# A change to a kernel

A Trainium2 kernel in raw Bass. Each change is traced through the code before it is run; then its result is given, and at the end why.

## The inputs

From the reference program:

~~~python
kernel_name = 'mk_decoder_postln_d4_seqx_r8_ed93b0'
~~~

The reference program's inputs, by name, type and shape:

~~~text
x: float32 [4, 512, 128]
ctx_768: float32 [4, 77, 96]
L0_attn_Wq: float32 [128, 128]
L0_attn_gq: float32 [128]
L0_attn_bq: float32 [128]
L0_attn_Wk: float32 [128, 128]
L0_attn_gk: float32 [128]
L0_attn_bk: float32 [128]
L0_attn_Wv: float32 [128, 128]
L0_attn_gv: float32 [128]
L0_attn_bv: float32 [128]
L0_attn_Wp: float32 [128, 128]
L0_attn_bp: float32 [128]
L0_xattn_Wq: float32 [128, 128]
L0_xattn_bq: float32 [128]
L0_xattn_Wkv: float32 [256, 96]
L0_xattn_bkv: float32 [256]
L0_xattn_Wo: float32 [128, 128]
L0_xattn_bo: float32 [128]
L0_ffn_ln1_weight: float32 [128]
L0_ffn_ln1_bias: float32 [128]
L0_ffn_ln2_weight: float32 [128]
L0_ffn_ln2_bias: float32 [128]
L0_ffn_qkv_weight: float32 [192, 128]
L0_ffn_proj_weight: float32 [128, 128]
L0_ffn_router_weight: float32 [8, 128]
L0_ffn_moe_w1: float32 [8, 128, 256]
L0_ffn_moe_w2: float32 [8, 256, 128]
L1_attn_Win: float32 [128, 128]
L1_attn_b_in: float32 [128]
L1_attn_Wg: float32 [128, 128]
L1_attn_bg: float32 [128]
L1_attn_Wout: float32 [128, 128]
L1_attn_bout: float32 [128]
L1_attn_convw: float32 [128, 3]
L1_attn_convb: float32 [128]
L1_attn_A: float32 [128, 16]
L1_attn_Wb: float32 [128, 16]
L1_attn_bb: float32 [16]
L1_attn_Wc: float32 [128, 16]
L1_attn_bc: float32 [16]
L1_attn_Wdt: float32 [128, 128]
L1_attn_bdt: float32 [128]
L1_xattn_Wq: float32 [128, 128]
L1_xattn_bq: float32 [128]
L1_xattn_Wk: float32 [96, 128]
L1_xattn_bk: float32 [128]
L1_xattn_Wv: float32 [96, 128]
L1_xattn_bv: float32 [128]
L1_xattn_Wo: float32 [128, 128]
L1_xattn_bo: float32 [128]
L1_ffn_ln1_w: float32 [128]
L1_ffn_ln2_w: float32 [128]
L1_ffn_wq: float32 [128, 128]
L1_ffn_wk: float32 [128, 128]
L1_ffn_wv: float32 [128, 128]
L1_ffn_wo: float32 [128, 128]
L1_ffn_gate_w: float32 [8, 128]
L1_ffn_w1: float32 [8, 256, 128]
L1_ffn_w2: float32 [8, 128, 256]
L1_ffn_w3: float32 [8, 256, 128]
L2_attn_w_qkv: float32 [128, 16, 192]
L2_attn_b_qkv: float32 [16, 192]
L2_attn_w_out: float32 [16, 64, 128]
L2_attn_b_out: float32 [128]
L2_xattn_Wq: float32 [128, 512]
L2_xattn_Wk: float32 [96, 512]
L2_xattn_Wv: float32 [96, 512]
L2_xattn_Wout: float32 [512, 128]
L2_xattn_bout: float32 [128]
L2_ffn_g1: float32 [128]
L2_ffn_g2: float32 [128]
L2_ffn_wq: float32 [128, 128]
L2_ffn_wk: float32 [128, 32]
L2_ffn_wv: float32 [128, 32]
L2_ffn_wo: float32 [128, 128]
L2_ffn_gate: float32 [128, 4]
L2_ffn_w1: float32 [4, 128, 384]
L2_ffn_w2: float32 [4, 384, 128]
L2_ffn_w3: float32 [4, 128, 384]
L3_attn_Wq: float32 [128, 128]
L3_attn_Wk: float32 [128, 128]
L3_attn_Wv: float32 [128, 128]
L3_attn_Wr: float32 [128, 128]
L3_xattn_Wq: float32 [128, 1024]
L3_xattn_Wk: float32 [96, 1024]
L3_xattn_Wv: float32 [96, 1024]
L3_xattn_Wo: float32 [1024, 128]
L3_xattn_bo: float32 [128]
L3_xattn_q_down: float32 [128, 32]
L3_xattn_q_up: float32 [32, 1024]
L3_xattn_q_alpha: float32 [1]
L3_xattn_k_down: float32 [96, 32]
L3_xattn_k_up: float32 [32, 1024]
L3_xattn_k_alpha: float32 [1]
L3_xattn_v_down: float32 [96, 32]
L3_xattn_v_up: float32 [32, 1024]
L3_xattn_v_alpha: float32 [1]
L3_xattn_o_down: float32 [1024, 32]
L3_xattn_o_up: float32 [32, 128]
L3_xattn_o_alpha: float32 [1]
L3_xattn_Wk_ipa: float32 [96, 1024]
L3_xattn_Wv_ipa: float32 [96, 1024]
L3_ffn_router_weight: float32 [16, 128]
L3_ffn_e_bias: float32 [16]
L3_ffn_gate_w: float32 [16, 64, 128]
L3_ffn_up_w: float32 [16, 64, 128]
L3_ffn_down_w: float32 [16, 128, 64]
L3_ffn_sh_gate_w: float32 [128, 128]
L3_ffn_sh_up_w: float32 [128, 128]
L3_ffn_sh_down_w: float32 [128, 128]
~~~

## The kernel

This version passes the check below. Parts that the changes do not touch are left out, as marked.

~~~python
import math
from contextlib import ExitStack, contextmanager
from dataclasses import dataclass
import numpy as np
import concourse.bass as bass
from concourse import mybir
F32 = mybir.dt.float32
BF16 = mybir.dt.bfloat16
ALU = mybir.AluOpType
ACT = mybir.ActivationFunctionType
AX = mybir.AxisListType
FIRST, LAST = 0, 12
B, N, D = 4, 512, 128
TOK = B * N
TILES = TOK // 128
QT = N // 128
CTX, CD = 77, 96
# ... lines 18 to 61 left out
def pieces(stage, a):
# ... lines 63 to 88 left out
    if stage == "L1_ffn":
        return dict(n1w=g("ln1_w").reshape(-1, 1), n2w=g("ln2_w").reshape(-1, 1),
                    wq=g("wq").T, wk=g("wk").T, wv=g("wv").T, wo=g("wo").T, router=g("gate_w").T,
                    w1=kv_cols(g("w1").transpose(0, 2, 1), 256), w3=kv_cols(g("w3").transpose(0, 2, 1), 256),
                    w2=rows_tiled(g("w2").transpose(0, 2, 1).reshape(-1, 128)))
# ... lines 94 to 105 left out
    if stage == "L2_ffn":
        cos, sin = rope_tables(8)
        return dict(n1w=g("g1").reshape(-1, 1), n2w=g("g2").reshape(-1, 1),
                    wq=g("wq"), wqt=half_turn(g("wq"), 8), wk=repeat_heads(g("wk")), wkt=repeat_heads(half_turn(g("wk"), 8)),
                    wv=g("wv"), wo=g("wo"),
                    router=g("gate"), w1=kv_cols(g("w1"), 384), w3=kv_cols(g("w3"), 384),
                    w2=rows_tiled(g("w2").reshape(-1, 128)), cos=cos, sin=sin)
# ... lines 113 to 124 left out
    gate, up = (g(n).reshape(8, 128, 128).transpose(2, 0, 1).reshape(128, 1024) for n in ("gate_w", "up_w"))
    return dict(router=g("router_weight").T, ebias=np.broadcast_to(g("e_bias"), (128, 16)),
                w1=np.concatenate([gate, g("sh_gate_w").T], 1), w3=np.concatenate([up, g("sh_up_w").T], 1),
                w2=np.concatenate([rows_tiled(g("down_w").transpose(0, 2, 1).reshape(1024, 128)), g("sh_down_w").T], 1))
# ... lines 129 to 143 left out
    before = np.broadcast_to((np.arange(16)[None, :] < np.arange(16)[:, None]).astype(np.float32).reshape(1, 256), (128, 256))
# ... lines 145 to 169 left out
def weights(k, i):
    where, tile = k.where[i], k.W[i % 2]
    get = {n: tile[0:r, c:c + w] for n, (r, c, w) in where.items()}
    def ready(eng):
        eng.wait_ge(k.w_loaded[i], 16)
# ... lines 175 to 188 left out
def normalise(k, i, src, dst, eps, rms=False, scale=None, shift=None, store=False, again=None, logits=None):
    nc = k.nc
    w, w_ready = weights(k, i)
    P = k.P
# ... lines 193 to 195 left out
    with ExitStack() as st, phase(k) as (block, s):
        sb = lambda n, *shape: st.enter_context(nc.sbuf_tensor(f"{n}_{k.serial}", [128, *shape], F32))
# ... lines 198 to 200 left out
        mul, add = (sb("mul", TILES), sb("add", TILES)) if again else (k.RS, nmr)
        turned_by_a = (0, 2)
        @block.sync
        def _(sp):
            if store:
                for c in QT_:
                    ts = slice(4 * c, 4 * c + 4)
                    sp.wait_ge(s("norm_v"), 2 * (c + 1))
                    sp.wait_ge(s("norm_a"), 2 * (c + 1))
                    sp.dma_start(k.out[:, ts, :], dst[:, ts, :]).then_inc(k.stored, 16)
                sp.wait_ge(k.stored, 64)
        def turned(eng, c):
            eng.wait_ge(s("turned"), c + 1)
            return k.XT[:, N * c:N * (c + 1)], P[:, c, :]
        @block.vector
        def _(v):
            n = [0]
            def step(ins):
                n[0] += 1
                ins.then_inc(s("small"), 1)
                v.wait_ge(s("small"), n[0])
# ... lines 222 to 230 left out
            def copy(c):
                o, i_ = turned(v, c)
                if scale is not None and shift is not None:
                    v.tensor_scalar(o, i_, w[scale], w[shift], ALU.mult, ALU.add).then_inc(s("xt_v"), 1)
                elif scale is not None:
                    v.tensor_scalar(o, i_, w[scale], None, ALU.mult).then_inc(s("xt_v"), 1)
# ... lines 237 to 267 left out
        def _(a):
            def apply(c):
                for t in on_a:
                    t += 4 * c
                    a.activation(dst[:, t, :], src[:, t, :], ACT.Identity, scale=mul[:, t:t + 1],
                                 bias=0.0 if rms else add[:, t:t + 1]).then_inc(s("norm_a"), 1)
            def copy(c):
                o, i_ = turned(a, c)
                a.activation(o, i_, ACT.Identity, scale=1.0 if scale is None else w[scale],
# ... lines 277 to 286 left out
            if not store and scale is not None:
# ... lines 288 to 297 left out
        def _(pe):
            if store:
                return
            for c in QT_:
                pe.wait_ge(s("norm_v"), 2 * (c + 1))
                pe.wait_ge(s("norm_a"), 2 * (c + 1))
                for t in QT_:
                    last = pe.transpose(P[:, c, 128 * t:128 * (t + 1)], dst[:, 4 * c + t, :], k.ident[:])
                last.then_inc(s("turned"), 1)
            if logits is None:
                return
            stage, width = logits
            wr, ready = weights(k, stage)
            ready(pe)
            for c in QT_:
                pe.wait_ge(s("xt_a" if c in turned_by_a else "xt_v"), c // 2 + 1)
                for t in range(4 * c, 4 * c + 4):
                    pe.matmul(P[:, 7, width * t:width * (t + 1)], k.XT[:, 128 * t:128 * (t + 1)], wr["router"], start=True, stop=True)
def own_rows(k, g, s):
    for t in range(TILES):
        g.tensor_scalar(k.X[:, t, :], k.X[:, t, :], k.MV[:, t, 0:1], k.RS[:, t:t + 1], ALU.subtract, ALU.mult).then_inc(s("x"), 1)
def self_attention(k, i, causal, rope, vrep):
    nc, P = k.nc, k.P
    w, w_ready = weights(k, i)
    PAIRS, ROWS = NH // 2, 8 * len(PARTS)
    ITEMS, GROUPS = B * PAIRS, PAIRS // 2
    VH = NH // vrep
    SC = 8 ** -0.5
# ... lines 326 to 329 left out
    with ExitStack() as st, phase(k) as (block, s):
        sb = lambda n, *sh, dt=F32: st.enter_context(nc.sbuf_tensor(f"s{n}_{k.serial}", [128, *sh], dt))
        QA, KA = sb("qa", 2, PAIRS, N, dt=BF16), sb("ka", 2, PAIRS, N, dt=BF16)
        PT, VA = sb("pt", 3, 2, QT, N), sb("va", 2, QT, VH, 32)
        MB, MF = sb("mb", 2, QT, 128, dt=BF16), sb("mf", 2, QT, 2)
# ... lines 335 to 337 left out
        ZERO, ST = sb("zero", N, dt=BF16), sb("st", QT, 6)
# ... lines 339 to 364 left out
        for _, _, what, which in order:
# ... lines 366 to 371 left out
        def out_parts(eng, x, b):
            eng.wait_ge(s("cut_" + x), b + 1)
            eng.dma_start(scratch[x][128 * b:128 * (b + 1), :], PARTS_OF[:, "kq".index(x)].rearrange("p c n -> p (c n)")).then_inc(s("written_" + x), 16)
        def blank_rows(eng, b):
            eng.wait_ge(s("zero"), 1)
            for j in range(2):
                eng.dma_start(QA[64 * j + ROWS:64 * j + 64, b % 2], ZERO[0:64 - ROWS, :].unsqueeze(1).to_broadcast([64 - ROWS, PAIRS, N])).then_inc(
                    s(f"stack_q{b % 2}" if b else "early_q"), 16)
        def stacked(eng, x, b):
            y = "kq".index(x)
            eng.wait_ge(s("written_" + x), 16 * (b + 1))
            src = scratch[x][128 * b:128 * (b + 1), :].rearrange("(p j d) (c n) -> j c d p n", p=PAIRS, j=2, c=3)
            for first_, last_ in ((0, EARLY), (EARLY, PAIRS)) if b == 0 else ((0, PAIRS),):
                for j in range(2):
                    for c, pair in enumerate(PARTS):
                        eng.dma_start((KA, QA)[y][64 * j + 8 * c:64 * j + 8 * c + 8, b % 2, first_:last_], src[j, pair[1 - y], :, first_:last_]).then_inc(
                            s("early_" + x if b == 0 and first_ == 0 else f"stack_{x}{b % 2}"), 16)
        @block.sync
        def _(sp):
            blank_rows(sp, 0)
            blank_rows(sp, 1)
            out_parts(sp, "k", 0)
            sp.wait_ge(s("keys_ready"), 1)
            stacked(sp, "k", 0)
            for b in range(1, B):
                out_parts(sp, "k", b)
                if b == 1:
                    load_weights(k, i + 1)
                    sp.wait_ge(s("keys_ready"), 2)
                else:
                    sp.wait_ge(s("score_t"), QT * PAIRS * (b - 1))
                    blank_rows(sp, b)
                stacked(sp, "k", b)
                out_parts(sp, "q", b)
                stacked(sp, "q", b)
        @block.tensor
        def _(pe):
            w_ready(pe)
            taken = {"v": 0, "a": 0}
            def bank():
                for ch in "va":
                    if taken[ch]:
                        pe.wait_ge(s("out_" + ch), taken[ch])
# ... lines 415 to 510 left out
            def step(ins):
                own[0] += 1
                ins.then_inc(s("own"), 1)
                v.wait_ge(s("own"), own[0])
# ... lines 515 to 633 left out
        def _(g):
# ... lines 635 to 641 left out
            def step(ins):
                own[0] += 1
                ins.then_inc(s("own_g"), 1)
                g.wait_ge(s("own_g"), own[0])
# ... lines 646 to 657 left out
            def placed(n):
# ... lines 659 to 663 left out
                rows = MB[:, n % 2].rearrange("p t (j r) -> p t j r", j=2)
# ... lines 665 to 683 left out
def l2_attn(k, i):
    nc, P = k.nc, k.P
# ... lines 686 to 688 left out
    SC = 192 ** -0.5
    BANK_S, BANK_T, BANK_O, BANK_Y, BANK_P = 0, 2, 4, 6, 7
    start = [0, 128, 384, 768, 1280]
    with ExitStack() as st, phase(k) as (block, s):
        sb = lambda n, *sh: st.enter_context(nc.sbuf_tensor(f"d_{n}", [128, *sh], F32))
        BT = sb("bt", 4, 2, N)
        E, PT = sb("e", 2, 2, 1280), sb("pt", 2, 2, QT, N)
        QR, KR, RAW, MOVED = sb("qr", 2, N), sb("kr", 2, N), sb("raw", 2, 2, N), sb("moved", 2, 2, N)
        BY_COS, BY_SIN = sb("by_cos", 2, 2, N), sb("by_sin", 2, N)
        VP, OT = sb("vp", 3, QT, 128), sb("ot", 2, N)
        MN, SM, RC, CO = sb("mn", 2, QT, 2), sb("sm", 2, QT, 2), sb("rc", 2, QT, 2), sb("co", 128)
        ST = sb("st", QT, 6)
# ... lines 701 to 709 left out
        def _(sp):
            def distance(n):
                if n >= 4:
                    sp.wait_ge(s("biased"), 2 * QT * (n - 3))
                g = n % PAIRS
                sp.dma_start(BT[:, n % 4, :, :], k.alibi[:, 2 * g:2 * g + 2, :]).then_inc(s(f"bias_{n % 4}"), 16)
            for n in range(4):
                distance(n)
            load_weights(k, i + 1)
            for n in range(ITEMS):
                if 4 <= n + 1 < ITEMS:
                    distance(n + 1)
                for m in range(2):
                    sp.wait_ge(s("raw"), 2 * n + m + 1)
                    if n >= 2:
                        sp.wait_ge(s("by_sin"), 2 * (n - 2) + m + 1)
                    for r in range(4):
                        sp.dma_start(MOVED[32 * r:32 * r + 32, n % 2, m, :], RAW[32 * (r ^ 1):32 * (r ^ 1) + 32, n % 2, m, :]).then_inc(s(f"moved_{n % 2}{m}"), 16)
# ... lines 728 to 838 left out
                v.tensor_tensor(x, x, P[:, BANK_Y, :], ALU.add).then_inc(s("added"), 1)
# ... lines 840 to 904 left out
        def _(g):
            def rope(n, m):
                g.wait_ge(s("by_sin"), 2 * n + m + 1)
                if n >= 2:
                    g.wait_ge(s("score"), QT * (n - 1))
                g.tensor_tensor((QR, KR)[m][:, n % 2, :], BY_COS[:, n % 2, m, :], BY_SIN[:, m, :], ALU.add).then_inc(s("roped"), 1)
            def shares(n, j):
                u = QT - 1 - j
                g.wait_ge(s("recip"), QT * n + j + 1)
                for h in range(2):
                    e = piece(n, h, u)
                    last = g.tensor_tensor(e, e, RC[:, n % 2, u, h:h + 1].to_broadcast([128, 128 * (u + 1)]), ALU.mult)
                last.then_inc(s("shares"), 1)
            for n in range(ITEMS + 3):
                for j in range(QT):
                    if j % 2 == 1 and 0 <= n - 1 < ITEMS:
                        rope(n - 1, j // 2)
                    if j >= 1 and 0 <= n - 2 < ITEMS:
                        shares(n - 2, j - 1)
                    if j == 0 and 0 <= n - 3 < ITEMS:
                        shares(n - 3, QT - 1)
def merge_low_rank(k, i):
    w, w_ready = weights(k, i)
    P = k.P
    with k.nc.sbuf_tensor("al", [128, 4], F32) as al, phase(k) as (block, s):
        @block.tensor
        def _(pe):
            w_ready(pe)
            for c in range(8):
                last = pe.matmul(P[:, c // 4, 128 * (c % 4):128 * (c % 4 + 1)], w["ups"][0:RANK, 128 * c:128 * (c + 1)], w["downs"][0:RANK, :],
                                 start=True, stop=True)
                if c % 4 == 3:
                    last.then_inc(s("product"), 1)
            for n in (1, 2):
                r = slice(RANK * n, RANK * (n + 1))
                for u in range(2):
                    pe.matmul(P[0:CD, 2 * n + u, :], w["downs"][r, 0:CD], w["ups"][r, 512 * u:512 * (u + 1)],
                              start=True, stop=True).then_inc(s("product"), 1)
            for c in range(8):
                last = pe.matmul(P[:, 6 + c // 4, 128 * (c % 4):128 * (c % 4 + 1)], w["odt"][:, 128 * c:128 * (c + 1)], w["ou"],
                                 start=True, stop=True)
                if c % 4 == 3:
                    last.then_inc(s("product"), 1)
        @block.vector
        def _(v):
            w_ready(v)
            v.tensor_scalar(al[:], w["alpha"], 1.0 / RANK, None, ALU.mult).then_inc(s("al"), 1)
            v.wait_ge(s("al"), 1)
            for n in range(8):
                name, rows = (("wqt", 128), ("wk", CD), ("wv", CD), ("wo", 128))[n // 2]
                v.wait_ge(s("product"), n + 1)
                d = w[name][0:rows, 512 * (n % 2):512 * (n % 2 + 1)]
                v.scalar_tensor_tensor(d, P[0:rows, n, :], al[0:rows, n // 2:n // 2 + 1], d, ALU.mult, ALU.add)
@dataclass(frozen=True)
class Context:
# ... lines 960 to 967 left out
    def per(self):
        return 16 // self.heads
    @property
    def units(self):
# ... lines 972 to 978 left out
def context_attention(k, i, c):
    nc, P = k.nc, k.P
    w, w_ready = weights(k, i)
    U, UB, H, SC = c.units, c.in_batch, c.heads, c.dh ** -0.5
# ... lines 983 to 1004 left out
    with ExitStack() as st, phase(k) as (block, s):
        sb = lambda n, *sh: st.enter_context(nc.sbuf_tensor(f"x{n}_{k.serial}", [128, *sh], F32))
        ED = 3 if c.narrow else 2
        E, PT, VP = sb("e", ED, 16, CTX), sb("pt", 2, 10, 128), sb("vp", 2, 10, 128)
        PN = E if c.narrow else sb("pn", ED, 16 * CTX)
        ST = sb("st", c.per, 6)
        MX, SM, RC = (sb(n, 2, len(c.segs), 16) for n in ("mx", "sm", "rc"))
        if c.narrow:
            KT, VT = sb("kt", B * CTX), sb("vt", B * CTX)
            KB, VB, QB = sb("kb", 2, 4, CTX), sb("vb", 2, 16, CTX), sb("qb", 2, N)
        else:
            KT, VT = sb("kt", c.pairs, B * CTX), sb("vt", c.pairs, B * CTX)
# ... lines 1017 to 1019 left out
        outs = ["k"] if c.narrow else [f"k{p}" for p in range(c.pairs)]
        outs += [o.replace("k", "v") for o in outs]
        def turned(e, n):
            t, a, rows, _ = chunks[n]
# ... lines 1024 to 1030 left out
        def _(sp):
            load_weights(k, i + 1)
        @block.tensor
        def _(pe):
            w_ready(pe)
            for n, o in enumerate(outs):
# ... lines 1037 to 1040 left out
                dst = P[:, 4 + n % 4, 0:B * CTX]
# ... lines 1042 to 1077 left out
            def scores(n):
# ... lines 1079 to 1083 left out
                for f in range(2):
                    if n:
                        pe.wait_ge(s("sub"), 2 * (n - 1) + f + 1)
                    for m in (2 * f, 2 * f + 1):
                        t, h0 = n * c.per + 4 * m // H, 4 * m % H
                        if c.narrow:
                            rows = slice(32 * m, 32 * m + 32)
# ... lines 1091 to 1103 left out
            def result(n):
# ... lines 1105 to 1109 left out
                for t in range(c.per):
                    mine = [m for m, ch in enumerate(chunks) if ch[0] == t]
# ... lines 1112 to 1130 left out
        def prepared(eng, n, o):
            kind, p = o[0], int(o[1:] or 0)
            eng.wait_ge(s("prep"), n + 1)
            dst = KT if kind == "k" else VT
            return dst[:] if c.narrow else dst[:, p, :], P[:, 4 + n % 4, 0:B * CTX], w["b" + kind] if c.narrow else None
        @block.scalar
        def _(a):
# ... lines 1138 to 1145 left out
            def keys(b):
# ... lines 1147 to 1154 left out
                else:
                    a.activation(KP[:, b % 2, :].rearrange("p (u j) -> p u j", u=2), P[:, 4:6, 0:4 * CTX], ACT.Copy).then_inc(s("t_free"), 1)
# ... lines 1157 to 1180 left out
            def exponentials(n):
                for f in range(2):
                    a.wait_ge(s("sub"), 2 * n + f + 1)
                    e = E[:, n % ED, 8 * f:8 * f + 8, :].rearrange("p h j -> p (h j)")
                    a.activation(e, e, ACT.Exp, scale=SC).then_inc(s("exp"), 1)
# ... lines 1186 to 1199 left out
        def _(v):
            w_ready(v)
            v.tensor_tensor(k.X[:], k.X[:], w["bo"].unsqueeze(1).to_broadcast([128, TILES, D]), ALU.add).then_inc(s("biased"), 1)
            for n, o in enumerate(outs):
                if n % 2 == 1:
                    d, src, bias = prepared(v, n, o)
                    if bias is None:
                        v.tensor_copy(d, src).then_inc(s("prep_v"), 1)
                    else:
                        v.tensor_scalar(d, src, bias, None, ALU.add).then_inc(s("prep_v"), 1)
# ... lines 1210 to 1231 left out
            def sums(n, f):
                e = E[:, n % ED, 8 * f:8 * f + 8, :]
                v.wait_ge(s("exp"), 2 * n + f + 1)
                for g, (k0, k1) in enumerate(c.segs):
                    v.tensor_reduce(SM[:, n % 2, g, 8 * f:8 * f + 8], e[:, :, k0:k1], AX.X, ALU.add).then_inc(s("sum"), 1)
                ns[0] += len(c.segs)
            def add(n):
# ... lines 1239 to 1242 left out
                v.tensor_tensor(x, x, P[:, 7, 0:128 * c.per], ALU.add).then_inc(s("added"), 1)
                v.wait_ge(s("added"), n + 1)
                row_means(k, v, s, ST, k.X, range(c.per * n, c.per * (n + 1)), c.per * (n + 1))
            for n in range(U + LAG_X):
                if 0 <= n - LAG_X < U:
                    add(n - LAG_X)
                if n < U:
# ... lines 1250 to 1253 left out
                    v.wait_ge(s("sum"), ns[0])
# ... lines 1255 to 1258 left out
        def _(g):
# ... lines 1260 to 1263 left out
            def spread(dst, src, b, c0, n, done):
                heads = w["heads"][:, c0:c0 + n].unsqueeze(2).to_broadcast([128, n, CTX])
                g.tensor_tensor(dst[:, b % 2], src[:, CTX * b:CTX * (b + 1)].unsqueeze(1).to_broadcast([128, n, CTX]), heads, ALU.mult).then_inc(done, 1)
            def build_keys(b):
                if b >= 2:
                    if c.narrow:
                        g.wait_ge(s("s_full"), 2 * UB * (b - 1))
                    else:
                        g.wait_ge(s("t_full"), at[f"keys {b - 2}"] + 1)
                if c.narrow:
                    spread(KB, KT, b, NH, 4, s("built_k"))
                    return
                for f in range(2):
                    last = g.tensor_scalar(KB[:, b % 2, :, CTX * f:CTX * (f + 1)], KT[:, :, CTX * b:CTX * (b + 1)], w["heads"][:, f:f + 1], None, ALU.mult)
                last.then_inc(s("built_k"), 1)
            def build_values(b):
                if b >= 2:
                    g.wait_ge(s("t_full"), at[f"values {b - 2}"] + 1)
                if c.narrow:
                    spread(VB, VT, b, 0, NH, s("built_v"))
                    return
                vt = VT[:, :, CTX * b:CTX * (b + 1)]
                vl = VL[:, b % 2].rearrange("p (u j) -> p u j", j=step)
                for f in range(2):
                    half = w["heads"][:, f:f + 1]
                    g.tensor_scalar(VM[:, b % 2, :, 64 * f:64 * f + 64], vt[:, :, 0:64], half, None, ALU.mult)
                    last = g.tensor_scalar(vl[:, :, LEFT * f:LEFT * (f + 1)], vt[:, :, 64:CTX], half, None, ALU.mult)
                last.then_inc(s("built_v"), 1)
            def shares(n):
                g.wait_ge(s("recip"), n + 1)
                over = lambda m, n_: RC[:, n % 2, m].unsqueeze(2).to_broadcast([128, 16, n_])
                e = E[:, n % ED]
                if c.narrow:
                    g.tensor_tensor(e, e, over(0, CTX), ALU.mult).then_inc(s("shares"), 1)
                    return
                if n >= ED:
                    g.wait_ge(s("t_full"), at[f"turn {n - ED}"] + 1)
                p = PN[:, n % ED]
                g.tensor_tensor(p[:, 0:1024].rearrange("p (h j) -> p h j", j=64), e[:, :, 0:64], over(0, 64), ALU.mult)
                rest = p[:, 1024:].rearrange("p (h j) -> p h j", j=LEFT)
                for m, (k0, k1) in enumerate(c.segs):
                    k0 = max(k0, 64)
                    last = g.tensor_tensor(rest[:, :, k0 - 64:k1 - 64], e[:, :, k0:k1], over(m, k1 - k0), ALU.mult)
                last.then_inc(s("shares"), 1)
            g.wait_ge(s("prep_a"), len(outs) // 2)
            g.wait_ge(s("prep_v"), len(outs) // 2)
            for b in range(2):
                build_keys(b)
                build_values(b)
            for n in range(U):
                if n % UB == 0 and 0 < n // UB < B - 1:
                    build_keys(n // UB + 1)
                shares(n)
                if n % UB == 1 and 0 < n // UB < B - 1:
                    build_values(n // UB + 1)
def l0_attn(k, i):
    nc, P = k.nc, k.P
    w, w_ready = weights(k, i)
    with ExitStack() as st, phase(k) as (block, s):
        sb = lambda n, sh: st.enter_context(nc.sbuf_tensor(n, sh, F32))
        S = [sb(f"l0_{n}", [128, TOK]) for n in "qkv"]
        VT, G, M = sb("l0_vt", [128, TILES, 128]), sb("l0_g", [128, B, 128]), sb("l0_m", [128, B, 128])
        stats, mv, col = sb("l0_st", [128, 3, 4, 6]), sb("l0_mv", [128, 3, 2]), sb("l0_col", [128, 3, 6])
        ST = sb("l0_rows", [128, QT, 6])
        bank0 = (0, 4, 0)
        @block.sync
        def _(sp):
            load_weights(k, i + 1)
        @block.tensor
        def _(pe):
            w_ready(pe)
            for j, n in enumerate(("wq", "wk", "wv")):
                if j == 2:
                    pe.wait_ge(s("sig"), 4)
                for c in range(4):
                    pe.matmul(P[:, bank0[j] + c, :], w[n], k.XT[:, N * c:N * (c + 1)], start=True, stop=True).then_inc(s("proj"), 1)
# ... lines 1340 to 1362 left out
        def _(v):
# ... lines 1364 to 1394 left out
            for b in range(B):
                v.wait_ge(s("y"), b + 1)
                x = k.X[:, QT * b:QT * (b + 1), :].rearrange("p t d -> p (t d)")
                v.tensor_tensor(x, x, P[:, 4 + b, :], ALU.add).then_inc(s("added"), 1)
                v.wait_ge(s("added"), b + 1)
                row_means(k, v, s, ST, k.X, range(QT * b, QT * (b + 1)), QT * (b + 1))
        @block.scalar
        def _(a):
            for j in range(3):
                a.wait_ge(s("inv"), j + 1)
                a.activation(col[:, j, 2:3], col[:, j, 1:2], ACT.Sqrt).then_inc(s("root"), 1)
                a.wait_ge(s("affine"), j + 1)
                for c in range(4):
                    a.activation(S[j][:, N * c:N * (c + 1)], P[:, bank0[j] + c, :], ACT.Sigmoid, scale=col[:, j, 3:4],
                                 bias=col[:, j, 5:6]).then_inc(s("sig"), 1)
            a.activation(k.warm[:], k.ones[0:1, 0:1], ACT.Sqrt)
def l0_ffn_attention(k, i):
    nc, P = k.nc, k.P
# ... lines 1413 to 1415 left out
    with ExitStack() as st, phase(k) as (block, s):
        sb = lambda n, sh: st.enter_context(nc.sbuf_tensor(n, sh, F32))
        QKV = sb("f_qkv", [128, 2, B, 384])
        PR, SC, RD = sb("f_pr", [128, len(pairs), 128]), sb("f_sc", [128, 2, len(pairs), NH]), sb("f_rd", [128, B, NH])
        ST = sb("f_st", [128, QT, 6])
        MX, O, OT = sb("f_mx", [128, B, NH]), sb("f_o", [128, 2, B, 128]), sb("f_ot", [128, 2, N])
        @block.sync
        def _(sp):
            load_weights(k, i + 1)
        @block.tensor
        def _(pe):
            w_ready(pe)
            def qkv(r):
                if r >= 1:
                    pe.wait_ge(s("qkv_copied"), 4 * r)
                for q in range(B):
                    t = QT * q + r
                    pe.matmul(P[:, q, 0:384], k.XT[:, 128 * t:128 * (t + 1)], w["wqkv"], start=True, stop=True).then_inc(s("qkv"), 1)
            qkv(0)
            qkv(1)
            for r in range(QT):
# ... lines 1437 to 1443 left out
                if r >= 1:
                    pe.wait_ge(s("added"), r)
# ... lines 1446 to 1449 left out
        def _(a):
            def copies(r):
                if r >= 2:
                    a.wait_ge(s("o"), r - 1)
                for q in range(B):
                    a.wait_ge(s("qkv"), 4 * r + q + 1)
                    a.activation(QKV[:, r % 2, q, :], P[:, q, 0:384], ACT.Copy).then_inc(s("qkv_copied"), 1)
            def exponentials(r):
                a.wait_ge(s("shifted"), r + 1)
                a.activation(SC[:, r % 2], SC[:, r % 2], ACT.Exp, scale=8 ** -0.5).then_inc(s("exp"), 1)
            def out_turned(r):
                a.wait_ge(s("ot"), r + 1)
                a.activation(OT[:, r % 2, :], P[:, 4, :], ACT.Copy).then_inc(s("ot_copied"), 1)
# ... lines 1463 to 1480 left out
            def step(ins):
                n[0] += 1
                ins.then_inc(s("step"), 1)
                v.wait_ge(s("step"), n[0])
# ... lines 1485 to 1528 left out
                v.tensor_tensor(tiles(k.Hs), tiles(k.X), P[:, 5, :].rearrange("p (q d) -> p q d", d=128), ALU.add).then_inc(s("added"), 1)
# ... lines 1530 to 1543 left out
def l1_attn(k, i):
    nc, P = k.nc, k.P
# ... lines 1546 to 1550 left out
    with ExitStack() as st, phase(k) as (block, s):
        sb = lambda n, *sh: st.enter_context(nc.sbuf_tensor(f"m_{n}", [128, *sh], F32))
        XC, CV, XS, Z = sb("xc", B, N + 2), sb("cv", 2, 2, N), sb("xs", B, N), sb("z", B, N)
        AB, RE, DT, DTX = sb("ab", B, N), sb("re", B, N), sb("dt", B, N), sb("dtx", B, N)
        BE, BX, H, HC = sb("be", 2, N), sb("bx", 2, N), sb("h", 2, N), sb("hc", 2, N)
        YZ, ST = sb("yz", 2, N), sb("st", QT, 6)
# ... lines 1557 to 1561 left out
        def _(sp):
            load_weights(k, i + 1)
        @block.tensor
        def _(pe):
# ... lines 1566 to 1581 left out
            def rows(b):
# ... lines 1583 to 1609 left out
            def out(b):
                pe.wait_ge(s("yz"), b + 1)
                for t in range(QT):
                    last = pe.matmul(P[:, BANK_Y + b % 2, 128 * t:128 * (t + 1)], YZ[:, b % 2, 128 * t:128 * (t + 1)], w["wout"], start=True, stop=True)
                last.then_inc(s("out_full"), 1)
# ... lines 1615 to 1695 left out
        def _(g):
            for e in (0, N + 1):
                last = g.memset(XC[:, :, e:e + 1], 0.0)
            last.then_inc(s("edges"), 1)
            w_ready(g)
            g.tensor_tensor(k.X[:], k.X[:], w["bout"].unsqueeze(1).to_broadcast([128, TILES, D]), ALU.add).then_inc(s("offset"), 1)
            def delta(b):
                g.wait_ge(s("re"), b + 1)
                g.wait_ge(s("ab"), 2 * b + 2)
                g.tensor_tensor(DT[:, b, :], RE[:, b, :], AB[:, b, :], ALU.add).then_inc(s("dt"), 1)
                g.wait_ge(s("dt"), b + 1)
                g.tensor_tensor(DTX[:, b, :], DT[:, b, :], XS[:, b, :], ALU.mult).then_inc(s("dtx"), 1)
            for b in range(B):
                delta(b)
            g.wait_ge(s("dtx"), B)
            for m in range(ALLS):
                g.wait_ge(s("be"), m + 1)
                if m >= 2:
                    g.wait_ge(s("scan"), m - 1)
                g.tensor_tensor(BX[:, m % 2, :], BE[:, m % 2, :], DTX[:, m // NS, :], ALU.mult).then_inc(s("bx"), 1)
        @block.vector
        def _(v):
# ... lines 1718 to 1722 left out
            def step(ins):
                own[0] += 1
                ins.then_inc(s("own"), 1)
                v.wait_ge(s("own"), own[0])
# ... lines 1727 to 1737 left out
            def rows(b):
# ... lines 1739 to 1753 left out
            def out(m):
                v.wait_ge(s("c_full"), m + 1)
                v.wait_ge(s("scan"), m + 1)
                if m >= 2:
                    v.wait_ge(s("summed"), m - 1)
                v.scalar_tensor_tensor(HC[:, m % 2, :], P[:, BANK_C + m % 2, :], w["bc"][:, m % NS:m % NS + 1], H[:, m % 2, :],
                                       ALU.add, ALU.mult).then_inc(s("hc"), 1)
            def gated(b):
# ... lines 1762 to 1765 left out
            def add(b):
# ... lines 1767 to 1769 left out
                v.tensor_tensor(x, x, P[:, BANK_Y + b % 2, :], ALU.add).then_inc(s("added"), 1)
                v.wait_ge(s("added"), b + 1)
# ... lines 1772 to 1791 left out
def l3_attn(k, i):
    nc, P = k.nc, k.P
    w, w_ready = weights(k, i)
    SC = 128 ** -0.5
    with ExitStack() as st, phase(k) as (block, s):
        sb = lambda n, sh: st.enter_context(nc.sbuf_tensor(n, sh, F32))
        PK, E, WT = (sb(f"a_{n}", [128, B, QT, 128]) for n in ("pk", "e", "wt"))
        ST = sb("a_st", [128, QT, 6])
# ... lines 1800 to 1802 left out
        def _(sp):
            load_weights(k, i + 1)
        @block.tensor
        def _(pe):
# ... lines 1807 to 1822 left out
            for b in range(B):
                pe.wait_ge(s("wr"), b + 1)
# ... lines 1825 to 1831 left out
        def _(a):
            for n in range(2 * B):
                a.wait_ge(s("shifted"), n + 1)
                a.activation(E[:, n % B, :, :], E[:, n % B, :, :], ACT.Exp, scale=SC).then_inc(s("exp"), 1)
            a.activation(k.warm[:], k.ones[0:1, 0:1], ACT.Sqrt)
        @block.vector
        def _(v):
            w_ready(v)
            own = [0]
            def step(ins):
                own[0] += 1
                ins.then_inc(s("step"), 1)
                v.wait_ge(s("step"), own[0])
            over = lambda c: c.unsqueeze(2).to_broadcast([128, QT, 128])
            for j in range(2):
                for b in range(B):
# ... lines 1848 to 1858 left out
                    v.tensor_tensor(E[:, b, :, :], x, over(MX[:, j, b, :]), ALU.add).then_inc(s("shifted"), 1)
                for b in range(B):
                    x = P[:, b, :].rearrange("p (t d) -> p t d", d=128) if j == 0 else PK[:, b, :, :]
                    v.wait_ge(s("exp"), B * j + b + 1)
                    step(v.tensor_reduce(SM[:, j, b, :], E[:, b, :, :], AX.X, ALU.add))
                    step(v.reciprocal(SM[:, j, b, :], SM[:, j, b, :]))
                    step(v.tensor_tensor(WT[:, b, :, :], x, over(SM[:, j, b, :]), ALU.mult))
                    v.tensor_tensor(WT[:, b, :, :], WT[:, b, :, :], E[:, b, :, :], ALU.mult).then_inc(s("weighted"), 1)
            for b in range(B):
                v.wait_ge(s("gk"), b + 1)
                step(v.tensor_copy(GK[:, b:b + 1], P[:, b, 128:129]))
                v.tensor_scalar(WR[:, b, :], w["wr"], GK[:, b:b + 1], None, ALU.mult).then_inc(s("wr"), 1)
# ... lines 1871 to 1873 left out
            for b in range(B):
                v.wait_ge(s("y"), b + 1)
                x = k.X[:, QT * b:QT * (b + 1), :].rearrange("p t d -> p (t d)")
                v.tensor_tensor(x, x, P[:, 4 + b, :], ALU.add).then_inc(s("added"), 1)
                v.wait_ge(s("added"), b + 1)
                row_means(k, v, s, ST, k.X, range(QT * b, QT * (b + 1)), QT * (b + 1))
def experts(k, i, units, gated, func, E, mode, ahead, steps, hidden_in=None):
    nc, P = k.nc, k.P
    w, w_ready = weights(k, i)
    U, nb = len(units), len(units[0][0])
    RING, ALL_U = ahead + 1, 4 * len(units)
    n_up, n_out = [0], [0]
# ... lines 1886 to 1891 stand in the diff
        HT, SG, ST = sb("h", RING, nb, N), sb("g", 2, N), sb("st", 4, 6)
# ... lines 1893 to 1898 stand in the diff
        def _(pe):
            w_ready(pe)
            def up(q):
                x = k.XT[:, N * (q // U):N * (q // U + 1)]
                for f, col in enumerate(units[q % U][0]):
                    j = n_up[q] + f
                    if j >= 2:
                        pe.wait_ge(s("act"), j - 1)
                    pe.matmul(P[:, PG + j % 2, :], w["w1"][:, col:col + 128], x, start=True, stop=True).then_inc(s("gate"), 1)
                    if gated:
                        if j >= 2:
                            pe.wait_ge(s("hidden"), j - 1)
                        pe.matmul(P[:, PU + j % 2, :], w["w3"][:, col:col + 128], x, start=True, stop=True).then_inc(s("up"), 1)
            def down(q):
                pe.wait_ge(s("hidden") if gated else s("act"), n_up[q + 1])
# ... lines 1914 to 1920 stand in the diff
                                             start=n == 0, stop=n == len(parts) - 1)
                    last.then_inc(s("y"), 1)
            for q in range(ALL_U + ahead):
                if q < ALL_U:
# ... lines 1925 to 1930 stand in the diff
        @block.scalar
# ... lines 1932 to 1946 stand in the diff
            blocks = [(q, f) for q in range(ALL_U) for f in range(len(units[q % U][0]))]
            own, made = [0], [0]
            def hidden():
                j = made[0]
                q, f = blocks[j]
                made[0] += 1
                slot_free(v, q)
                v.wait_ge(s("act"), j + 1)
                v.wait_ge(s("up"), j + 1)
                v.tensor_tensor(HT[:, q % RING, f, :], SG[:, j % 2, :], P[:, PU + j % 2, :], ALU.mult).then_inc(s("hidden"), 1)
            def step(ins):
                own[0] += 1
                ins.then_inc(s("step"), 1)
                if gated and own[0] % steps == 0 and made[0] < n_up[ahead]:
                    hidden()
                v.wait_ge(s("step"), own[0])
# ... lines 1963 to 1990 left out
                v.tensor_tensor(t2, xj, xi, ALU.is_gt)
                step(v.tensor_tensor(t1, xj, xi, ALU.is_ge))
                step(v.tensor_tensor(t1, t1, earlier, ALU.mult))
                step(v.tensor_tensor(t1, t1, t2, ALU.max))
                step(v.tensor_reduce(out, t1, AX.X, ALU.add))
                step(v.tensor_scalar(out, out, top - 0.5, None, ALU.is_lt))
            def per(c, n=E):
                return c.to_broadcast([128, TILES, n])
            def routed():
                lg = P[:, 7, 0:TILES * E].rearrange("p (t e) -> p t e", e=E)
                if mode == "groups":
                    v.tensor_copy(L[:], lg).then_inc(s("shifted"), 1)
                    v.wait_ge(s("exp"), 1)
                    w_ready(v)
                    step(v.tensor_tensor(L[:], SCO[:], w["ebias"].unsqueeze(1).to_broadcast([128, TILES, E]), ALU.add))
                    x4 = L[:].rearrange("p t (g e) -> p (t g) e", e=4)
                    sel4 = SEL[:].rearrange("p t (g e) -> p (t g) e", e=4)
                    choose(x4, TILES * 4, 4, 2, sel4)
                    step(v.tensor_tensor(sel4, sel4, x4, ALU.mult))
                    step(v.tensor_reduce(GS[:].rearrange("p t g -> p (t g)"), sel4, AX.X, ALU.add))
                    choose(GS[:], TILES, 4, 2, GM[:])
                    step(v.tensor_tensor(x4, x4, GM[:].rearrange("p t g -> p (t g)").unsqueeze(2).to_broadcast([128, TILES * 4, 4]), ALU.mult))
                    choose(L[:], TILES, E, 4, SEL[:])
                    step(v.tensor_tensor(SEL[:], SEL[:], SCO[:], ALU.mult))
                    step(v.tensor_reduce(c1[:, :, 0], SEL[:], AX.X, ALU.add))
# ... lines 2016 to 2022 stand in the diff
                v.wait_ge(s("exp"), 1)
                if mode == "plain":
                    step(v.tensor_reduce(c1[:, :, 0], SCO[:], AX.X, ALU.add))
                    choose(SCO[:], TILES, E, 2, SEL[:])
                    step(v.tensor_tensor(SEL[:], SEL[:], SCO[:], ALU.mult))
                else:
                    v.wait_ge(s("shifted"), 1)
                    choose(L[:], TILES, E, 2, SEL[:])
                    step(v.tensor_tensor(SEL[:], SEL[:], SCO[:], ALU.mult))
                    step(v.tensor_reduce(c1[:, :, 0], SEL[:], AX.X, ALU.add))
                step(v.reciprocal(c2[:], c1[:]))
# ... lines 2034 to 2044 stand in the diff
                        if e is None:
                            last = v.tensor_tensor(x, x, y, ALU.add)
                        else:
# ... lines 2048 to 2054 stand in the diff
                step(v.tensor_tensor(k.X[:], k.X[:], hidden_in[:], ALU.add))
            for q in range(ALL_U + ahead):
                while gated and q < ALL_U and made[0] < n_up[q + 1]:
# ... lines 2058 to 2063 stand in the diff
    return [([128 * (blocks * e + f) for f in range(blocks)],
             [(e, [(f, ALL, w["w2"][:, 128 * (blocks * e + f):128 * (blocks * e + f + 1)]) for f in range(blocks)])]) for e in range(n)]
def l3_units(k, i):
    w, _ = weights(k, i)
    units = [([128 * p], [(2 * p + h, [(0, slice(64 * h, 64 * h + 64), w["w2"][64 * h:64 * h + 64, 128 * p:128 * (p + 1)])]) for h in range(2)])
             for p in range(8)]
    return units + [([1024], [(None, [(0, ALL, w["w2"][:, 1024:1152])])])]
def begin(k, i):
    nc, P = k.nc, k.P
    with phase(k) as (block, s):
        @block.sync
        def _(sp):
            sp.dma_start(k.X[:], k.x_in).then_inc(s("x"), 16)
            load_weights(k, i)
        @block.scalar
        def _(a):
            a.dma_start(k.cst[:], k.const_in).then_inc(s("const"), 16)
            a.dma_start(k.CT[:], k.ctx_in).then_inc(s("ctx"), 16)
            a.wait_ge(s("ctx"), 16)
        @block.gpsimd
        def _(g):
            g.memset(k.ones[:], 1.0)
        @block.tensor
        def _(pe):
            pe.wait_ge(s("x"), 16)
            pe.wait_ge(s("const"), 16)
            for c in range(4):
                for t in range(4):
                    last = pe.transpose(P[:, c, 128 * t:128 * (t + 1)], k.X[:, 4 * c + t, :], k.ident[:])
                last.then_inc(s("turned"), 1)
        @block.vector
        def _(v):
            v.wait_ge(s("const"), 16)
            v.tensor_copy(k.identb[:], k.ident[:])
            for c in range(4):
                v.wait_ge(s("turned"), c + 1)
                v.tensor_copy(k.XT[:, N * c:N * (c + 1)], P[:, c, :])
def build(nc, x, const, ctx, alibi, wd, where, out):
    k = Ctx()
    k.nc, k.x_in, k.const_in, k.ctx_in, k.alibi, k.wd, k.where, k.out, k.serial = nc, x, const, ctx, alibi, wd, where, out, 0
    sb = lambda n, sh, dt=F32: nc.alloc_sbuf_tensor(n, sh, dt)
    k.X, k.XT = sb("X", [128, TILES, D]), sb("XT", [128, TOK])
    k.W = [sb(f"W{n}", [128, max([w.shape[1] for j, w in enumerate(wd) if j % 2 == n])]) for n in range(2)]
    k.CT = sb("CT", [CD, 3, B * CTX])
    k.cst = sb("cst", [128, 529])
    k.ident, k.before = k.cst[:, 0:128], k.cst[:, 256:512].rearrange("p (i j) -> p i j", j=16)
# ... lines 2110 to 2113 left out
    k.P = nc.alloc_psum_tensor("P", [128, 8, 512], F32)
    k.pool, k.phases = [[nc.alloc_semaphore(f"count{j}_{n}") for n in range(40)] for j in range(2)], 0
# ... lines 2116 to 2118 left out
    for i in range(FIRST, LAST):
        with ExitStack() as st:
            if STAGES[i] in ("L0_ffn", "L1_ffn", "L2_ffn"):
                k.Hs = st.enter_context(nc.sbuf_tensor(f"Hs{i}", [128, TILES, D], F32))
            if "ffn" in STAGES[i]:
                k.WE = st.enter_context(nc.sbuf_tensor(f"WE{i}", [128, TILES, 16], F32))
# ... lines 2125 to 2127 left out
def run_stage(k, i, name):
# ... lines 2129 to 2133 left out
    elif name == "L0_ffn":
        with nc.sbuf_tensor("NX0", [128, TILES, D], F32) as nx:
# ... lines 2136 to 2143 left out
    elif name == "L1_ffn":
        with nc.sbuf_tensor("NX1", [128, TILES, D], F32) as nx:
            normalise(k, i, k.X, nx, 1e-5, scale="n1w", again=1e-5)
        self_attention(k, i, causal=False, rope=False, vrep=1)
        with nc.sbuf_tensor("NX2", [128, TILES, D], F32) as nx:
# ... lines 2149 to 2154 left out
    elif name == "L2_ffn":
        eps = 1.1920928955078125e-07
        with nc.sbuf_tensor("NX3", [128, TILES, D], F32) as nx:
            normalise(k, i, k.X, nx, 1e-5, scale="n1w", again=eps)
        self_attention(k, i, causal=True, rope=True, vrep=4)
        with nc.sbuf_tensor("NX4", [128, TILES, D], F32) as nx:
# ... lines 2161 to 2195 left out
~~~

## The check

Each version is built for the chip and then run in the instruction-level simulator with its race detector on. The run must end, and the outputs must be finite and agree with the reference within bounds. A version can fail by a data race, a semaphore race, a deadlock, NaN or inf, wrong values, a read of memory that it has not written, or a refusal by the build. The simulator fills memory that was never written with NaN and refuses most reads of bytes that still belong to an earlier tile. The race detector takes semaphore waits and drains, with what follows from them, as order. Queue order serves between TensorE's matmuls and transposes, except in the row-tile case below; on another engine it does not order a compute instruction's write after an earlier compute instruction's read, whatever the distance. It also counts as data races, when nothing orders them, two engines on one PSUM bank and 32-partition quadrant, reads included; two matmuls from different row tiles of one tiling mode into one bank and quadrant; and two Pool instructions in which different Q7 cores both read or both write the same 16 partitions, the cores being counted from each operand's start partition. A wait on an engine's compute instruction covers its earlier compute instructions. Most reads of SBUF or PSUM bytes last written under another tensor's name are refused, padding included.

## Change 1, to the kernel above

~~~diff
--- before.py
+++ after.py
@@ -1886,6 +1886,10 @@
     for q in range(ALL_U):
         n_up.append(n_up[-1] + len(units[q % U][0]))
         n_out.append(n_out[-1] + len(units[q % U][1]))
+    second = [m == 1 for q in range(ALL_U) for m in range(len(units[q % U][1]))]
+    shared = any(second)
+    def taken(eng, j):
+        eng.wait_ge(s("scaled" if second[j] else "added"), second[:j + 1].count(second[j]))
     k.serial += 1
     with ExitStack() as st, phase(k) as (block, s):
         sb = lambda n, *sh: st.enter_context(nc.sbuf_tensor(f"e_{n}_{k.serial}", [128, *sh], F32))
@@ -1893,6 +1897,7 @@
         L, SCO, SEL = sb("l", TILES, E), sb("sco", TILES, E), sb("sel", TILES, E)
         c1, c2, T1, T2 = sb("c1", TILES, 1), sb("c2", TILES, 1), sb("t1", 1024), sb("t2", 1024)
         GS, GM = sb("gs", TILES, 4), sb("gm", TILES, 4)
+        SUM2, SCALED = (sb("sum2", 2, N), sb("scaled", 2, N)) if shared else (None, None)
         WE = k.WE[:, :, 0:E]
         PG, PU, PY = 0, 2, 4
         @block.tensor
@@ -1914,7 +1919,7 @@
                 for m, (_, parts) in enumerate(units[q % U][1]):
                     j = n_out[q] + m
                     if j >= 2:
-                        pe.wait_ge(s("added"), j - 1)
+                        taken(pe, j - 2)
                     for t in range(4):
                         for n, (blk, rows, w2) in enumerate(parts):
                             last = pe.matmul(P[:, PY + j % 2, 128 * t:128 * (t + 1)], HT[rows, q % RING, blk, 128 * t:128 * (t + 1)], w2,
@@ -1925,6 +1930,9 @@
                     up(q)
                 if q >= ahead:
                     down(q - ahead)
+        per_chunk = sum(second) // 4
+        def sums_before(n):
+            return n - (n + per_chunk - 1) // per_chunk if per_chunk else 0
         def slot_free(eng, q):
             if q >= RING:
                 eng.wait_ge(s("y"), n_out[q - RING + 1])
@@ -1932,15 +1940,30 @@
         def _(a):
             a.wait_ge(s("shifted"), 1)
             a.activation(SCO[:], L[:], ACT.Sigmoid if mode == "groups" else ACT.Exp).then_inc(s("exp"), 1)
-            for q in range(ALL_U):
-                if not gated:
+            def scaled(q):
+                c, j, n = q // U, n_out[q] + 1, second[:n_out[q] + 1].count(True)
+                if q == 0:
+                    a.wait_ge(s("chosen"), 1)
+                a.wait_ge(s("y"), j + 1)
+                if q % U == 0 and c >= 2:
+                    a.wait_ge(s("both"), c - 1)
+                elif q % U and n >= 2:
+                    a.wait_ge(s("sum2"), sums_before(n - 1))
+                for t in range(4):
+                    dst = SUM2[:, c % 2, 128 * t:128 * (t + 1)] if q % U == 0 else SCALED[:, n % 2, 128 * t:128 * (t + 1)]
+                    last = a.activation(dst, P[:, PY + j % 2, 128 * t:128 * (t + 1)], ACT.Copy, scale=k.WE[:, 4 * c + t, units[q % U][1][1][0]:units[q % U][1][1][0] + 1])
+                last.then_inc(s("scaled"), 1)
+            for q in range(ALL_U + ahead):
+                if not gated and q < ALL_U:
                     slot_free(a, q)
-                for f in range(len(units[q % U][0])):
+                for f in range(len(units[q % U][0]) if q < ALL_U else 0):
                     j = n_up[q] + f
                     a.wait_ge(s("gate"), j + 1)
                     if gated and j >= 2:
                         a.wait_ge(s("hidden"), j - 1)
                     a.activation(SG[:, j % 2, :] if gated else HT[:, q % RING, f, :], P[:, PG + j % 2, :], func).then_inc(s("act"), 1)
+                if q >= ahead and len(units[(q - ahead) % U][1]) == 2:
+                    scaled(q - ahead)
             a.activation(k.warm[:], k.ones[0:1, 0:1], ACT.Sqrt)
         @block.vector
         def _(v):
@@ -2016,7 +2039,8 @@
                     step(v.tensor_scalar(c1[:], c1[:], 1e-20, None, ALU.add))
                     step(v.reciprocal(c1[:], c1[:]))
                     step(v.tensor_scalar(c1[:], c1[:], 2.5, None, ALU.mult))
-                    step(v.tensor_tensor(WE, SEL[:], per(c1[:]), ALU.mult))
+                    v.tensor_tensor(WE, SEL[:], per(c1[:]), ALU.mult).then_inc(s("chosen"), 1)
+                    v.wait_ge(s("chosen"), 1)
                     return
                 step(v.tensor_reduce(c1[:, :, 0], lg, AX.X, ALU.max))
                 v.tensor_tensor(L[:], lg, per(c1[:]), ALU.subtract).then_inc(s("shifted"), 1)
@@ -2034,11 +2058,12 @@
                 step(v.tensor_tensor(WE, SEL[:], per(c2[:]), ALU.mult))
             def out(q):
                 c = q // U
-                for m, (e, _) in enumerate(units[q % U][1]):
-                    j = n_out[q] + m
+                for e, _ in units[q % U][1][0:1]:
+                    j = n_out[q]
+                    mine = second[:j].count(False)
                     v.wait_ge(s("y"), j + 1)
-                    if j:
-                        v.wait_ge(s("added"), j)
+                    if mine:
+                        v.wait_ge(s("added"), mine)
                     for t in range(4):
                         x = k.X[:, 4 * c + t, :]
                         y = P[:, PY + j % 2, 128 * t:128 * (t + 1)]
@@ -2048,7 +2073,12 @@
                             last = v.scalar_tensor_tensor(x, y, k.WE[:, 4 * c + t, e:e + 1], x, ALU.mult, ALU.add)
                     last.then_inc(s("added"), 1)
                 if q % U == U - 1:
-                    v.wait_ge(s("added"), n_out[q + 1])
+                    v.wait_ge(s("added"), second[:n_out[q + 1]].count(False))
+                    if shared:
+                        x = k.X[:, 4 * c:4 * c + 4, :].rearrange("p t d -> p (t d)")
+                        v.wait_ge(s("sum2"), (c + 1) * (per_chunk - 1))
+                        v.tensor_tensor(x, x, SUM2[:, c % 2, :], ALU.add).then_inc(s("both"), 1)
+                        v.wait_ge(s("both"), c + 1)
                     row_means(k, v, s, ST, k.X, range(4 * c, 4 * c + 4), 4 * (c + 1))
             routed()
             if hidden_in is not None:
@@ -2058,6 +2088,20 @@
                     hidden()
                 if q >= ahead:
                     out(q - ahead)
+        @block.gpsimd
+        def _(g):
+            n = 0
+            for q in range(ALL_U if shared else 0):
+                c = q // U
+                if len(units[q % U][1]) < 2:
+                    continue
+                n += 1
+                if q % U == 0:
+                    continue
+                g.wait_ge(s("scaled"), n)
+                if q % U > 1:
+                    g.wait_ge(s("sum2"), sums_before(n - 1))
+                g.tensor_tensor(SUM2[:, c % 2, :], SUM2[:, c % 2, :], SCALED[:, n % 2, :], ALU.add).then_inc(s("sum2"), 1)
 ALL = slice(0, 128)
 def expert_units(k, i, n, blocks):
     w, _ = weights(k, i)
~~~

### Trace

1. The hunks in order, with no judgement.
 - Hunk 1 adds `second`, `shared` and `taken(eng, j)`, which picks semaphore `scaled` or `added`.
 - Hunk 2 adds SBUF tensors `SUM2` and `SCALED`, each [128, 2, 512] fp32, only if `shared`.
 - Hunk 3: PE's wait before reusing bank `PY + j % 2` becomes `taken(pe, j - 2)`.
 - Hunk 4 adds `per_chunk` and `sums_before`.
 - Hunk 5: ScalarE gets `scaled(q)`, which reads PSUM bank 4 or 5 and writes `SUM2` or `SCALED`; its loop grows to `ALL_U + ahead`.
 - Hunk 6: the last routing step increments `chosen` instead of passing through `step`.
 - Hunk 7: VectorE's `out` keeps only output 0 of each unit.
 - Hunk 8: VectorE waits `sum2`, adds `SUM2` into `k.X` and increments `both`.
 - Hunk 9: Pool adds `SCALED` into `SUM2` and increments `sum2`.

2. Shapes of the lists. `l3_units` gives 8 units of two outputs and one of a single output, so U = 9, ALL_U = 36, and `n_out[9c + r]` = 17c + 2r. `second` is F,T eight times and then F, for each chunk. `per_chunk` = 32 // 4 = 8. `expert_units` gives one output per unit, so there `second` is all False, `shared` is False, both new tensors are None, and `taken(pe, j - 2)` waits `added` >= j - 1, the old wait. In `out`, `mine` equals j. Those stages keep their old order, and the Pool body is empty for them.

3. Does PE overwrite a bank still being read? For j = 2 it waits `added` >= 1 (output 0, VectorE). For j = 3 it waits `scaled` >= 1 (output 1, ScalarE). For j = 17, the start of chunk 1, it waits on j = 15, which is second: `scaled` >= 8. For j = 18 it waits on j = 16: `added` >= 9. Each increment is on the last of four reads. The two readers sit on different banks: at q = 0 VectorE is on bank 4 and ScalarE on bank 5. ScalarE reads j = 18 on bank 4 only after `y` >= 19, which follows `added` for j = 16. The Trainium skill's PSUM page makes any two engines on one bank and quadrant an error; these waits keep them apart. The two row tiles (rows 0-63 and 64-127) write different banks, and a bank is handed on only after its output has been read.

4. Can the queues lock? ScalarE at trip q = ahead does `act` for unit `ahead`, then `scaled(0)`, which waits `chosen` and `y` >= 2. VectorE inside `routed` needs `act` only for the first `ahead` blocks, all issued before `scaled(0)`. After routing it needs `act` of block `ahead`, also before `scaled(0)`. PE runs `down(0)` after `up(ahead)`; its first two outputs wait on no evacuation. Middle trip: `down(1)` at j = 3 waits `scaled` >= 1, which follows from `y` >= 2. At the chunk end VectorE waits `sum2` >= 7(c + 1), which needs `scaled(9c + 7)`, issued by ScalarE one trip before the matching `out`. For c >= 2 `scaled` waits `both` >= c - 1, from chunk c - 2. No cycle shows.

5. Legality. `a.activation(..., ACT.Copy, scale=k.WE[...:e+1])` reads PSUM, takes a [128, 1] scale and writes SBUF fp32, which ScalarE allows. Pool's add has three SBUF operands and touches no PSUM. `WE` is ordered before ScalarE by `chosen`, incremented on the instruction that writes it. The 8 KiB of growth falls only on the L3 stage; the total cannot be formed, since other sizes are left out.

6. Who writes `SUM2` before Pool's first add? ScalarE at q = 0 writes `SUM2[:, 0]` and makes `scaled` = 1. Pool at q = 1 waits `scaled` >= 2, so that write is covered. Later adds in a chunk wait `sum2` >= `sums_before(n - 1)`: at q = 2, n = 3, that is 2 - 9 // 8 = 1. That side closes.

7. Who writes the `SCALED` slot that Pool reads? ScalarE's index is `second[:n_out[q] + 1].count(True)`. The slice stops before index `n_out[q] + 1`, the second output itself. At q = 1, `n_out[1]` = 2, the slice is F, T, F, and n = 1. The destination is therefore `SCALED[:, 1]`. Pool's counter starts at 0 and does `n += 1` before its `q % U == 0` test: q = 0 gives n = 1, q = 1 gives n = 2. Pool waits `scaled` >= 2 and reads `SCALED[:, n % 2, :]` = `SCALED[:, 0]`. The two counts differ by one.

8. Is the difference undone anywhere? ScalarE's guard is `sums_before(n - 1)` with its zero-based n: at n = 3 it waits `sum2` >= 1, right for slot reuse with its own numbering. Pool's n is one-based and suits its waits on `scaled` and `sum2`, but it is also the slot index, with no subtraction. At q = 10 in chunk 1, `n_out` = 19, ScalarE's n = 9 (slot 1) and Pool's n = 10 (slot 0). At q = 34, ScalarE's n = 31 (slot 1) and Pool's n = 32 (slot 0). Every Pool add reads the opposite slot.

9. What is in slot 0 at the first Pool add? ScalarE's first `scaled` (q = 0) went to `SUM2`, its second (q = 1) to slot 1. The first write of slot 0 is the third, at q = 2, where n = 2. That one needs `y` >= 6, and PE's j = 5 must first see `taken(pe, 3)`, i.e. `scaled` >= 2, then run four matmuls. Pool is released by the same `scaled` >= 2 and has nothing else to do. So its read begins with slot 0 never written under the name `SCALED`: either NaN fill or bytes of an earlier tensor.

10. Is that pair of accesses also unordered? ScalarE's write of slot 0 at q = 2 waits `sum2` >= `sums_before(1)` = 1 - 8 // 8 = 0, which always holds. Nothing orders it after Pool's read of slot 0, so it is a data race too. It comes second in time, because the write needs further PE work after the increment that frees Pool.

11. Remaining places. VectorE's final add waits `sum2` for all seven adds of the chunk, and its earlier `added` waits cover `k.X`; `both` precedes `row_means`. Those are ordered. Replacing the last `step` in `routed` may skip one `hidden()` call, and the main `while` loop makes it up.

12. Weighing: the slot index in `SCALED[:, n % 2, :]` disagrees between writer and reader on every trip. The fault met first should be Pool's first add reading a half of `SCALED` that nothing has written; behind it lie the race on the same slot and wrong sums. The forecast is a refused read of unwritten or stale memory, with the data race as the main alternative report.

Verdict before the run: it reads memory that it has not written, or goes out of bounds (chance of passing: 3 in 100).

### Result

The version read memory that it had not written, or went out of bounds.

~~~text
RuntimeError: Attempt to read data for sbuf tensor e_scaled_24 (id: 273) accessed memory that's potentially conflicting with
  - xvt_22 (line 1006, 
~~~

## Trying a fix

Steps 7 to 9 found this fault: `e_scaled_24` in the message is `SCALED`, whose unwritten slot 0 overlaps bytes of `xvt_22`, where the printed message is cut. The slot in Pool's add must match ScalarE's zero-based count; Pool's waits need the one-based one.

~~~diff
--- before.py
+++ after.py
@@ -2102,5 +2102,5 @@
                 if q % U > 1:
                     g.wait_ge(s("sum2"), sums_before(n - 1))
-                g.tensor_tensor(SUM2[:, c % 2, :], SUM2[:, c % 2, :], SCALED[:, n % 2, :], ALU.add).then_inc(s("sum2"), 1)
+                g.tensor_tensor(SUM2[:, c % 2, :], SUM2[:, c % 2, :], SCALED[:, (n - 1) % 2, :], ALU.add).then_inc(s("sum2"), 1)
 ALL = slice(0, 128)
 def expert_units(k, i, n, blocks):
~~~

At q = 1 Pool now reads slot 1, which `scaled` >= 2 covers. At q = 3 ScalarE rewrites slot 1 after `sum2` >= 1, and at q = 10 after `sum2` >= 7, so reuse is ordered too. The patch adds no space, wait or increment. The remaining risk is a second fault hidden behind the early stop, perhaps in the scaled copies or the chunk-end add; the counts traced so far agree. Chance of passing: 90 in 100.

The patched version passed the check.

The pass confirms that Pool now reads the slot ScalarE filled, and that slot reuse and the chunk-end add hold in the simulator; the patched version was not run on a chip. The patch cures the fault: it changes the bytes read and adds no order. It gives up no overlap and no part of the change. No other printed line needs the same mend.

## Why change 1 failed

The check states the rule: most reads of bytes last written under another tensor's name are refused. Before the change neither buffer existed: VectorE took every output straight from PSUM under one index `j`, so no output was handed on through an SBUF slot that two counters had to name alike.

A chip would be harmed too (not run). By the code, every Pool add takes the opposite slot, so stale or wrongly timed sums enter `k.X`.

The trace in hindsight. Step 7 decided it, by evaluating both indices at the first handover, and step 8 showed that nothing undoes the difference; the counts in both hold.

Step 9 left open whether slot 0 would hold NaN fill or bytes of an earlier tensor; the message settles it as the latter. The race named in step 10 was not reported. The patched version does not have it: with matching slots, ScalarE's `sum2` wait at n = 3 (>= 1) covers the first reuse, of slot 1. Step 5 left the space total unformed because sizes are left out; the program ran as far as the read, so space was not the obstacle.

To carry over. When a change hands a double-buffered tensor from one engine to another and each keeps its own counter, evaluate both slot indices at the first handover, noting whether each counter is taken before or after its increment. A counter that is right for a semaphore wait can be off by one as a slot index.
